# A change to a kernel

A Trainium2 kernel in raw Bass. Each change is traced through the code before it is run; then its result is given, and at the end why.

## The inputs

From the reference program:

~~~python
kernel_name = 'mk_gnn_resnorm_d1_gnn_r8_579c97'
_drawn_inputs = setup_inputs
def setup_inputs(seed: int=0):
    np.random.seed(seed)
    _w = jnp.asarray
    def _rec_inputs():
        import jax
        import jax.numpy as jnp
        _gk = jax.random.key(seed)
        x = -0.0001006 + 1 * jax.random.normal(jax.random.fold_in(_gk, 1), (6250, 96), jnp.float32)
        _s = jax.random.randint(jax.random.fold_in(_gk, 2), (50000,), 0, 6250, jnp.int32)
        _d = jax.random.randint(jax.random.fold_in(_gk, 3), (50000,), 0, 6250, jnp.int32)
        _loop = jnp.arange(6250, dtype=jnp.int32)
        src = jnp.concatenate([_s, _d, _loop])
        dst = jnp.concatenate([_d, _s, _loop])
        _o = jnp.argsort(dst, stable=True)
        src = src[_o]
        dst = dst[_o]
        return (x, src, dst)
    x, src, dst = _rec_inputs()
    def _L0_gnn_setup():
        import jax, jax.numpy as jnp
        import numpy as np
        N_NODES = 6250
        N_EDGES = 100000
        D_MODEL = 96
        HEADS = 4
        key = jax.random.key(seed)
        ks = jax.random.split(key, 6)
        scale = 1.0 / np.sqrt(D_MODEL)
        return {'embeds': jax.random.normal(ks[0], (N_NODES, D_MODEL), dtype=jnp.float32), 'qW': jax.random.normal(ks[1], (D_MODEL, D_MODEL), dtype=jnp.float32) * scale, 'kW': jax.random.normal(ks[2], (D_MODEL, D_MODEL), dtype=jnp.float32) * scale, 'vW': jax.random.normal(ks[3], (D_MODEL, D_MODEL), dtype=jnp.float32) * scale, 'rows': jax.random.randint(ks[4], (N_EDGES,), 0, N_NODES, dtype=jnp.int32), 'cols': jax.random.randint(ks[5], (N_EDGES,), 0, N_NODES, dtype=jnp.int32)}
    _L0_gnn_all = _L0_gnn_setup()
    _L0_gnn_in = {k: v for k, v in _L0_gnn_all.items() if k in ('qW', 'kW', 'vW')}
    del _L0_gnn_all
    return {'x': x, 'src': src, 'dst': dst, 'L0_gnn_qW': _L0_gnn_in['qW'], 'L0_gnn_kW': _L0_gnn_in['kW'], 'L0_gnn_vW': _L0_gnn_in['vW']}
def setup_inputs(seed=0):
    import zlib
    import numpy as np
    out = dict(_drawn_inputs(seed))
    spreads = {}
    factors = {}
    for name, (base, spread) in spreads.items():
        noise = np.random.default_rng([zlib.crc32(name.encode()), seed]).standard_normal(out[name].shape)
        drawn = base * np.exp(spread * noise) if base else spread * noise
        out[name] = jnp.asarray(drawn.astype(out[name].dtype))
    for name, factor in factors.items():
        out[name] = (out[name] * factor).astype(out[name].dtype)
    return out
~~~

## The kernel

This version passes the check below. Parts that the changes do not touch are left out, as marked.

~~~python
import concourse.bass as bass
from concourse import mybir
from contextlib import ExitStack
def gnn(nc, x, src, dst, qW, kW, vW, out):
    f32, i32, u16 = mybir.dt.float32, mybir.dt.int32, mybir.dt.uint16
    f16, bf16 = mybir.dt.float16, mybir.dt.bfloat16
    ALU = mybir.AluOpType
    ACT = mybir.ActivationFunctionType
    AX = mybir.AxisListType
    P = 128
    N, D = x.shape
    E = src.shape[0]
    HEADS = 4
    DH = D // HEADS
    NB = (N + P - 1) // P
    LASTB = N - (NB - 1) * P
    EP, EC = 125, E // 125
    assert EP * EC == E
    RW = D + HEADS
    U = 5
    R = 8
    SU = 10
    KD = 4
    L = 2
    LS = (3, 4, 4, 4, 4)
    Y = 6
    GC = [140, 110, 130, 160, 160, 150]
    G = len(GC)
    assert sum(GC) == EC and all(c % SU == 0 for c in GC)
    PAD = NB * (P - 1)
    TS, GT, left = [], [], 0
    for g, c in enumerate(GC):
        held = EP * c + left
        TS.append((EP * c + min(left, PAD) + PAD) // P)
        if g < G - 1:
            GT.append((held - PAD) // P // U * U)
            left = held - P * GT[g]
        else:
            alone = -(-(held // P) // U) * U
    PAIRS = -(-NB // 2)
    assert PAIRS % U == 0
    MT = 2 * PAIRS
    GT.append(MT + alone)
    XC = PAD // P + U
    GW = [t + XC for t in GT[:-1]] + GT[-1:]
    NCH = -(-max(TS) // P)
    IW = P * NCH + 1
    assert XC <= min(GT) and max(GW) <= 3 * P and NCH <= 4
    H = SU
    GK = [c // H for c in GC]
    ROUNDS = [[(k, min(k + 10, K)) for k in range(0, K, 10)] for K in GK]
    TV0 = [sum(len(r) for r in ROUNDS[:g]) for g in range(G + 1)]
    KMAX = max(GK)
    C0 = [sum(GC[:g]) for g in range(G + 1)]
    V0 = [c // SU for c in C0]
    B0 = [sum(GT[:g]) // U for g in range(G + 1)]
    T0 = [b * U for b in B0]
    NT, NBT = T0[G], B0[G]
    NG = NBT - PAIRS // U
    MB = B0[G - 1]
    CMAX, TMAX = max(GC), max(TS)
    assert TMAX + 1 <= 512 and P * TMAX < 1 << 16 and IW >= max(GW)
    PC = 7
    NPC = NB // PC
    assert NPC * PC == NB
    PLAN = []
    def gathered(n):
        if not isinstance(n, int) or n >= MB + MT // U:
            return n - PAIRS // U
        return n if n < MB else MB + (n - MB) // 2
    def last_use(k):
        if k < MB:
            return k
        return MB + 2 * (k - MB) + 1 if k < MB + PAIRS // U else k + PAIRS // U
    def plan_iters(m, count, units=()):
        units = list(units) + [()] * (count - len(units))
        PLAN.append(("iters", m, 0, units))
        return m + count
    def plan_last(m):
        looped = max(m, MB + MT // U + 1)
        PLAN.append(("iters", m, 0, [()] * (looped - m)))
        reps = max(0, NBT - L - looped) // R
        PLAN.append(("loop", looped, reps))
        PLAN.append(("iters", looped + reps * R, 0, [()] * (NBT + 2 - looped - reps * R)))
    def shares(count, parts):
        return [count * k // parts for k in range(parts + 1)]
    def plan():
        def rank(g):
            return ([f"mark{i}" for i in range(4)] + [f"tally{r}" for r in range(len(ROUNDS[g]))]
                    + ["pair0", "pair1", "pair2", "pay", "count", "base0", "base1", "bounds"]
                    + [f"sel{i}" for i in range(7)] + ["table", "tree", "own"])
        between = {"mark3": (("lift", 0), ("lift", 1), ("project", 0)),
                   f"tally{len(ROUNDS[0]) - 1}": (("lift", 2),), "count": (("project", 1),),
                   "bounds": (("lift", 3), ("project", 2), ("lift", 4), ("project", 3)),
                   "table": (("lift", 5), ("project", 4), ("lift", 6), ("project", 5), ("project", 6))}
        for name in rank(0):
            PLAN.append(("piece", name, 0))
            for piece, i in between.get(name, ()):
                PLAN.append(("piece", piece, i))
        PLAN.append(("sort", 0, V0[0], V0[1]))
        for name in ("choose", "lower", "differ", "turn", "choice", "pick"):
            PLAN.append(("piece", name, 0))
        m = -L
        for g in range(1, G):
            end = B0[g] - LS[g - 1]
            count = end - m - 2
            names = rank(g) + ["choose"]
            units = V0[g + 1] - V0[g] + 1
            ranked = round(count * (105 * GC[g] + 12000) / (365 * GC[g] + 12000))
            at = shares(len(names), ranked)
            for k in range(ranked):
                m = plan_iters(m, 1)
                for name in names[at[k]:at[k + 1]]:
                    PLAN.append(("piece", name, g))
            at = shares(units, count - ranked)
            PLAN.append(("iters", m, g, [tuple(range(V0[g] + a, V0[g] + b)) for a, b in zip(at, at[1:])]))
            PLAN.append(("piece", "lower", g))
            m = plan_iters(m + count - ranked, 1)
            for name in ("differ", "turn", "choice"):
                PLAN.append(("piece", name, g))
            m = plan_iters(m, 1)
            PLAN.append(("piece", "pick", g))
            assert m == end
        plan_last(m)
    plan()
    kv_dram = nc.dram_tensor("kv_table", [NB * P, 2 * D], f32).ap()
    with ExitStack() as ctx:
        def sb(name, shape, dt):
            return ctx.enter_context(nc.sbuf_tensor(name, shape, dt))
        def pb(name, shape, dt):
            return ctx.enter_context(nc.psum_tensor(name, shape, dt))
        def sem(name):
            return ctx.enter_context(nc.semaphore(name))
        iota_i = sb("iota_i", [P, IW], i32)
        iota_f = sb("iota_f", [P, IW], f32)
        iota_s = sb("iota_s", [P, P, SU], f16)
        pos_h = sb("pos_h", [EP, GC[0]], f16)
        iota_u = sb("iota_u", [P, NB], u16)
        part_i = sb("part_i", [P, 1], i32)
        part_f = sb("part_f", [P, 1], f32)
        ident_f = sb("ident_f", [P, P], f32)
        iota_t = sb("iota_t", [P, P, U], bf16)
        ident_bf = sb("ident_bf", [P, P], bf16)
        tri_h = sb("tri_h", [P, P], f16)
        ones_h = sb("ones_h", [P, P], f16)
        last_p = sb("last_p", [P, 1], f32)
        weigh_h = sb("weigh_h", [P, P], f16)
        rows_f = sb("rows_f", [P, 4], f32)
        times_f = sb("times_f", [P, 4], f32)
        plus_f = sb("plus_f", [P, 4], f32)
        ident_h = sb("ident_h", [P, P], f16)
        w_all = sb("w_all", [D, 3 * D], f32)
        xlast = sb("xlast", [P, D], f32)
        qt = sb("qt", [P, NB, D], f32)
        acc = sb("acc", [P, NB, RW], f32)
        src_i = sb("src_i", [EP, EC], i32)
        dst_i = sb("dst_i", [EP, EC], i32)
        tmp_i = sb("tmp_i", [EP, CMAX], i32)
        bin_u = sb("bin_u", [EP, CMAX], u16)
# ... lines 160 to 162 left out
        same_u = sb("same_u", [EP, CMAX], u16)
        steps_m = sb("steps_m", [P, max(NB * CMAX, 2 * NPC * PC * D)], f16)
        place_m = sb("place_m", [EP, max(14 * CMAX, 6 * P * SU)], u16)
        kst_m = sb("kst_m", [EP, NB * (KMAX + 2)], f16)
        kb_m = sb("kb_m", [EP, NB * (KMAX + 2)], u16)
# ... lines 168 to 183 left out
        after = sb("after", [NB, IW], f16)
        wafter = sb("wafter", [NB, max(GW)], f16)
        where = sb("where", [P, NCH], f32)
        whose = sb("whose", [P, NCH], f32)
        choice = sb("choice", [P, NCH, max(GW)], f16)
        broken = sb("broken", [P, NCH, NB], f16)
        goes_on = sb("goes_on", [NB, P * NCH], f16)
        dif = sb("dif", [P, 2, P * NCH], f16)
        turned = sb("turned", [P, 2, NCH, P], f16)
        part = sb("part", [NB, 2, P], f16)
# ... lines 194 to 198 left out
        LW = P * SU
        held_b = ps_b_m[0:EP, :].bitcast(f16)[:, 0:3 * CMAX].rearrange("p (i c) -> p i c", i=3)
        def payload(g):
            return [(held_b if g else held)[:, i, 0:GC[g]] for i in range(3)]
        lhs_m = place_m[:, 0:6 * LW].bitcast(f16)
        lhs_1 = lhs_m[:, 0:2 * LW].rearrange("p (i q c) -> p i q c", i=2, c=SU)
        lhs_a = lhs_m[:, 2 * LW:4 * LW].rearrange("p (i q c) -> p i q c", i=2, c=SU)
        lhs_b = lhs_m[:, 4 * LW:6 * LW].rearrange("p (i q c) -> p i q c", i=2, c=SU)
        theta = steps_m[0:EP, 0:2 * SU * (TMAX + 1)].rearrange("p (i c t) -> p i c t", i=2, c=SU)
        cum_a = sb("cum_a", [P, max(TMAX + 1, max(GT))], f32)
        cum_b = sb("cum_b", [P, TMAX + 1], f32)
        bits_a = sb("bits_a", [P, max(GT)], i32)
        bits_b = sb("bits_b", [P, max(GT)], i32)
        spread_f = cum_a
        flip = sb("flip", [EP, CMAX], i32)
# ... lines 214 to 239 left out
        CH = PC * D
# ... lines 241 to 244 left out
        def end_bufs(memory, first):
            return [memory[:, i * CH:(i + 1) * CH].rearrange("p (b d) -> p b d", d=D)
                    for i in range(first, first + NPC)]
        xe = end_bufs(steps_m[:, 0:2 * NPC * CH].bitcast(f32), 0)
        yout = end_bufs(kv_m, 0)
        PARTS = [(0, 1), (1, 3), (3, 5), (5, NPC)]
        HALF = 4
# ... lines 252 to 256 left out
        ps_p = ps_r + ps_t
        ps_last = [ps_r[(NBT - 1) % R % 2]] + ps_q + ps_t
        s_x = [sem(f"s_x{i}") for i in range(4)]
        s_xe = [sem(f"s_xe{i}") for i in range(NPC)]
# ... lines 261 to 268 left out
        s_wide = sem("s_wide")
        s_times = sem("s_times")
        s_xpad = sem("s_xpad")
        s_xt = sem("s_xt")
        s_xtc = sem("s_xtc")
        s_prj = sem("s_prj")
        s_prjc = sem("s_prjc")
        s_kvst = [sem(f"s_kvst{i}") for i in range(3)]
        s_qi = sem("s_qi")
        s_own = sem("s_own")
        s_mark = sem("s_mark")
        s_tally = sem("s_tally")
        s_tev = sem("s_tev")
        s_cnt = sem("s_cnt")
        s_pre = sem("s_pre")
        s_after = sem("s_after")
        s_tab = sem("s_tab")
        s_blk = sem("s_blk")
        s_pos = sem("s_pos")
        s_lhs_a = sem("s_lhs_a")
        s_lhs = sem("s_lhs")
        s_half = sem("s_half")
        s_one_lhs = sem("s_one_lhs")
        s_theta = sem("s_theta")
        s_bin = sem("s_bin")
        s_dif = sem("s_dif")
        s_turn = sem("s_turn")
        s_turned = sem("s_turned")
        s_pick = sem("s_pick")
        s_choose = sem("s_choose")
        s_part = sem("s_part")
        s_zero = sem("s_zero")
        s_cum = sem("s_cum")
        s_sorted = sem("s_sorted")
        s_acc0 = sem("s_acc0")
        s_kv = [sem(f"s_kv{i}") for i in range(R)]
        s_oneT = sem("s_oneT")
        s_one = sem("s_one")
        s_onf = sem("s_onf")
        s_ot = sem("s_ot")
        s_q = sem("s_q")
        s_prod = sem("s_prod")
        s_score = sem("s_score")
        s_clip = sem("s_clip")
        s_exp = sem("s_exp")
        s_wv = sem("s_wv")
        s_res = sem("s_res")
        s_acc = sem("s_acc")
        s_den = sem("s_den")
        s_div = sem("s_div")
        s_var = sem("s_var")
        s_std = sem("s_std")
        s_inv = sem("s_inv")
        s_y = sem("s_y")
        s_ylast = sem("s_ylast")
        s_bn = sem("s_bn")
        s_last = sem("s_last")
        s_out = sem("s_out")
        s_past = sem("s_past")
        def wait(eng, s, v):
            if not (isinstance(v, int) and v <= 0):
                eng.wait_ge(s, v)
        def follow(eng, tiles, unit, pieces):
            for what in PLAN:
                if what[0] == "piece":
                    if what[1] in pieces:
                        pieces[what[1]](what[2])
                elif what[0] == "sort":
                    sort_stretch(eng, unit, *what[1:4])
                elif what[0] == "iters":
                    _, m0, g, units = what
                    for k, vs in enumerate(units):
                        late = eng is nc.tensor
                        sorts = [(g, v - late, (v - late) % 2) for v in vs if V0[g] <= v - late < V0[g + 1]]
                        tiles(m0 + k, (m0 + k) % R, sorts if unit else ())
                elif what[2]:
                    _, m0, reps = what
                    with eng.Fori(0, reps, 1) as i:
                        for k in range(R):
                            tiles(i * R + (m0 + k), (m0 + k) % R, ())
        def sort_stretch(eng, unit, g, v0, v1):
            if not unit:
                return
            a = min(v1, v0 + 2)
            b = a + max(0, v1 - 1 - a) // 2 * 2
            for v in range(v0, a):
                unit(g, v, v % 2)
            if b > a:
                with eng.Fori(a, b - 1, 2) as i:
                    for k in range(2):
                        unit(g, i + k, (a + k) % 2)
            for v in range(b, v1):
                unit(g, v, v % 2)
        def sums_of(g):
            return (ps_a, ps_b) if g == 0 else (ps_a[:, 0:256], ps_a[:, 256:512])
        def there(n):
            return not isinstance(n, int) or 0 <= n < NBT
        def blocks_of(engine, n):
            return nc.values_load_multi_w_load_instructions(
                blk_s[0:1, bass.ds(n * U, U)], engines=[engine], min_val=0, max_val=NB - 1,
                skip_runtime_bounds_check_because="clamped when the table is made")[1]
        block = ctx.enter_context(nc.Block())
        @block.sync
        def _(sp):
            def load_x(i, to, slot_sem):
                n = PC if i < NPC - 1 else PC - 1
                sp.dma_start(to[:, 0:n, :],
                             x[i * PC * P:(i * PC + n) * P, :].rearrange("(b p) d -> p b d", p=P)).then_inc(slot_sem, 16)
            src_rows = src.rearrange("(p c) -> p c", c=EC)
            sp.dma_start(src_i[:, 0:GC[0]], src_rows[:, 0:GC[0]]).then_inc(s_src[0], 16)
            load_x(0, xc[:, 0], s_x[0])
            for i, w in enumerate((qW, kW, vW)):
                sp.dma_start(w_all[:, i * D:(i + 1) * D], w).then_inc(s_w, 16)
            load_x(1, xc[:, 1], s_x[1])
            sp.dma_start(dst_i[:, :], dst.rearrange("(p c) -> p c", c=EC)).then_inc(s_dst, 16)
            for i in (2, 3):
                load_x(i, xc[:, i], s_x[i])
            sp.wait_ge(s_xpad, 1)
            sp.dma_start(xlast[0:LASTB, :], x[(NB - 1) * P:N, :]).then_inc(s_xl, 16)
            sp.dma_start(src_i[:, GC[0]:EC], src_rows[:, GC[0]:EC]).then_inc(s_src[1], 16)
            kv_rows = kv_dram.rearrange("(i b p) d -> i p b d", p=P, b=PC)
            for i in range(NPC):
                if i + 4 < NPC:
                    sp.wait_ge(s_xt, 2 * i + 2)
                    load_x(i + 4, xc[:, i % 4], s_x[i % 4])
                sp.wait_ge(s_prjc, PC * (i + 1))
                sp.dma_start(kv_rows[i], stg[:, i % 3, :, D:3 * D]).then_inc(s_kvst[i % 3], 16)
            sp.wait_ge(s_bin, V0[G])
            for i in range(NPC):
                load_x(i, xe[i], s_xe[i])
            for i in range(NPC):
                sp.wait_ge(s_y, min(i, NPC - 2) + 1)
                wait(sp, s_ylast, i - (NPC - 3))
                if i < NPC - 1:
                    sp.dma_start(out[i * PC * P:(i + 1) * PC * P, :].rearrange("(b p) d -> p b d", p=P),
                                 yout[i]).then_inc(s_out, 16)
                else:
                    sp.dma_start(out[i * PC * P:(NB - 1) * P, :].rearrange("(b p) d -> p b d", p=P),
                                 yout[i][:, 0:PC - 1, :]).then_inc(s_out, 16)
                    sp.dma_start(out[(NB - 1) * P:N, :], yout[i][0:LASTB, PC - 1, :]).then_inc(s_out, 16)
            sp.wait_ge(s_out, 16 * (NPC + 1))
        @block.gpsimd
        def _(pool):
            nc.gpsimd.iota(iota_i[:, :], [[1, IW]], base=0, channel_multiplier=0).then_inc(s_iota, 1)
            nc.gpsimd.iota(part_i[:, :], [[1, 1]], base=0, channel_multiplier=1).then_inc(s_iota, 1)
            nc.gpsimd.memset(ones_h[:, :], 1.0).then_inc(s_iota, 1)
            nc.gpsimd.memset(xlast[:, :], 0.0).then_inc(s_xpad, 1)
            for k, (a, b) in enumerate(((P * 8 - 1, 0), (-P * 8, 1), (-P * 8, 0), (P * 8, 0))):
                nc.gpsimd.memset(times_f[:, k:k + 1], float(a))
                last = nc.gpsimd.memset(plus_f[:, k:k + 1], float(b))
            last.then_inc(s_times, 1)
            nc.gpsimd.memset(dif[:, :, :], 0.0).then_inc(s_zero, 1)
            def copy_q(i):
                pool.wait_ge(s_prjc, PC * (i + 1))
                nc.gpsimd.tensor_copy(qt[:, i * PC:(i + 1) * PC, :], stg[:, i % 3, :, 0:D]).then_inc(s_qi, 1)
            for i in range(NPC):
                copy_q(i)
            pool.wait_ge(s_prj, NB)
            nc.gpsimd.memset(acc[:, :, :], 0.0).then_inc(s_acc0, 1)
            for i in range(3):
                pool.wait_ge(s_kvst[i], 16 * ((NPC - i + 2) // 3))
            pool.wait_ge(s_qi, NPC)
            for g in range(G):
                pool.wait_ge(s_sorted, g + 1)
                for n in range(B0[g], B0[g + 1] if g < G - 1 else NG):
                    nm = n % R
                    if n >= R:
                        pool.wait_ge(s_wv, last_use(n - R) + 1)
                    if Y <= n < MB:
                        pool.wait_ge(s_res, last_use(n - Y) + 1)
                    pool.sem_inc(s_past, 1)
                    for u in range(U):
                        nc.gpsimd.indirect_dma_start(
                            kv[:, nm, u, :], None, kv_dram,
                            bass.IndirectOffsetOnAxis(ap=dst_s[:, n * U + u:n * U + u + 1], axis=0)
                        ).then_inc(s_kv[nm], 16)
            pool.wait_ge(s_bin, V0[G])
            for i in range(NPC):
# ... lines 447 to 452 left out
        def _(pe):
            def transpose_x(i):
                pe.wait_ge(s_x[i % 4], 16 * (i // 4 + 1))
                if i == 0:
                    pe.wait_ge(s_const, 1)
                if i == NPC - 1:
                    pe.wait_ge(s_xl, 16)
                for h, (a, b) in enumerate(((0, 4), (4, PC))):
                    wait(pe, s_xtc, 2 * i + h - 1)
                    for j in range(a, b):
                        xb = xlast[:, :] if i * PC + j == NB - 1 else xc[:, i % 4, j, :]
                        last = nc.tensor.transpose(ps_q[h][0:D, (j - a) * P:(j - a + 1) * P], xb, ident_f[:, :])
                    last.then_inc(s_xt, 1)
            def project(i):
                for j in range(PC):
                    b = i * PC + j
                    if j == 0 or j == 4:
                        pe.wait_ge(s_xtc, 2 * i + 1 + (j == 4))
                    if j == 0 and i == 0:
                        pe.wait_ge(s_w, 48)
                    wait(pe, s_prjc, b - 3)
                    nc.tensor.matmul(ps_p[b % 4][:, 0:3 * D], xT[i % 2][:, j, :], w_all[:, :],
                                     start=True, stop=True).then_inc(s_prj, 1)
            def tally(g, r):
                C, K = GC[g], GK[g]
# ... lines 478 to 489 left out
            def count(g):
                pe.wait_ge(s_cnt, g + 1)
                nc.tensor.matmul(ps_a[:, 0:NB], tri_h[0:EP, :], cnt[:, :], start=True, stop=True)
                nc.tensor.matmul(ps_a[:, 64:64 + NB], ones_h[0:EP, :], cnt[:, :],
                                 start=True, stop=True).then_inc(s_pre, 1)
            def table(g):
                w = GW[g] if g < G - 1 else alone
                pe.wait_ge(s_after, g + 1)
                nc.tensor.matmul(ps_a[:, 0:w], weigh_h[0:NB, :], wafter[:, 0:w], start=True, stop=g == 0)
                if g:
                    nc.tensor.matmul(ps_a[:, 0:XC], ones_h[0:1, :], over_b[0:1, :], start=False, stop=True)
                for k in range(NCH):
                    for i in range(2):
                        last = nc.tensor.matmul(ps_a[:, 480 + 2 * k:482 + 2 * k], after[:, k * P + i:(k + 1) * P + i],
                                                coef[:, 2 * i:2 * i + 2], start=i == 0, stop=i == 1)
                last.then_inc(s_tab, 1)
# ... lines 506 to 521 left out
            def pick(g):
                w, parts = GW[g], [(k, min(P, TS[g] - k * P)) for k in range(-(-TS[g] // P))]
                pe.wait_ge(s_choose, g + 1)
                for i, ps in enumerate((ps_a, ps_b)):
# ... lines 526 to 529 left out
                    if g:
                        at = 0 if g < G - 1 else MT
                        last = nc.tensor.matmul(ps[:, at:at + XC], ident_h[:, :], over[:, i, :], start=False, stop=True)
                    if g < G - 1:
# ... lines 534 to 537 left out
            def unit(g, v, vm):
                w = TS[g] + 1
                first = isinstance(v, int) and v == V0[g]
                last = isinstance(v, int) and v == V0[g + 1] - 1
                if first:
                    pe.wait_ge(s_blk, g + 1)
                pe.wait_ge(s_theta, v + 1)
                for to, lhs, s_made in zip(sums_of(g), (lhs_a, lhs_b), (s_lhs_a, s_lhs)):
                    pe.wait_ge(s_made, v + 1)
                    for j in range(SU):
                        steps = theta_d[:, vm, :, j] if g == 0 and j < KD else theta[:, vm, j, 0:w]
                        mm = nc.tensor.matmul(to[:, 0:w], lhs[:, vm, :, j], steps,
                                              start=first and j == 0 and (g == 0 or lhs is lhs_a),
                                              stop=last and j == SU - 1 and (g == 0 or lhs is lhs_b))
                    if last and lhs is lhs_a:
                        mm.then_inc(s_half, 1)
                mm.then_inc(s_bin, 1)
            def tiles(m, mm, sorts):
                n, nm = m + 1, (mm + 1) % R
                if there(n):
                    blks = blocks_of(mybir.EngineType.PE, n)
                    if isinstance(n, int) and n == 0:
                        pe.wait_ge(s_qi, NPC)
                    pe.wait_ge(s_oneT, n + 1)
                    wait(pe, s_prod, n - 1)
                    for u in range(U):
                        last = nc.tensor.matmul(ps_q[nm % 2][:, u * D:(u + 1) * D],
                                                onehT[:, nm % 2, u * P:(u + 1) * P],
                                                qt[:, bass.ds(blks[u], 1), :].rearrange("p a d -> p (a d)"),
                                                start=True, stop=True)
                    last.then_inc(s_q, 1)
                n, nm = m - 1, (mm - 1) % R
                if there(n):
                    pe.wait_ge(s_wv, n + 1)
                    pe.wait_ge(s_onf, n + 1)
                    wait(pe, s_acc, U * (n - 1))
                    for u in range(U):
                        final = isinstance(n, int) and n == NBT - 1
                        to = ps_last[u][:, 0:RW] if final else ps_r[nm % 2][:, u * RW:(u + 1) * RW]
                        last = nc.tensor.matmul(to, oneh[:, nm % 2, u, :], wv[:, nm % 2, u, :],
                                                start=True, stop=True)
                        if final:
                            last.then_inc(s_last, 1)
                    if not final:
                        last.then_inc(s_res, 1)
                n, nm = m + 2, (mm + 2) % R
                if there(n):
                    pe.wait_ge(s_one, n + 1)
                    wait(pe, s_oneT, n - 1)
                    for u in range(U):
                        last = nc.tensor.transpose(ps_t[nm % 2][:, u * P // 2:(u + 1) * P // 2].bitcast(bf16),
                                                   ohb[:, nm % 4, :, u], ident_bf[:, :])
                    last.then_inc(s_ot, 1)
                for sort in sorts:
                    unit(*sort)
            follow(pe, tiles, unit, {"lift": transpose_x, "project": project, "count": count, "table": table, "turn": turn, "choice": pick,
                                     **{f"tally{r}": lambda g, r=r: tally(g, r) for r in range(max(len(r) for r in ROUNDS))}})
        @block.scalar
        def _(act):
# ... lines 597 to 601 left out
            def copy_xt(i):
                for h, (a, b) in enumerate(((0, 4), (4, PC))):
                    act.wait_ge(s_xt, 2 * i + h + 1)
                    wait(act, s_prj, (i - 2) * PC + b)
                    nc.scalar.activation(xT[i % 2][:, a:b, :].rearrange("p b n -> p (b n)"),
                                         ps_q[h][0:D, 0:(b - a) * P], ACT.Copy).then_inc(s_xtc, 1)
            def project(i):
                if i >= 3:
                    act.wait_ge(s_qi, i - 2)
                    act.wait_ge(s_kvst[i % 3], 16 * (i // 3))
                for j in range(PC):
                    b = i * PC + j
                    act.wait_ge(s_prj, b + 1)
                    nc.scalar.activation(stg[:, i % 3, j, :], ps_p[b % 4][:, 0:3 * D],
                                         ACT.Copy).then_inc(s_prjc, 1)
            def unit(g, v, vm, halves=(0, 1)):
                if isinstance(v, int) and v == V0[g]:
                    act.wait_ge(s_pos, g + 1)
                if 0 in halves:
# ... lines 621 to 629 left out
            def tally(g, r):
                K = GK[g]
                a, b = ROUNDS[g][r]
                if r == 0:
                    wait(act, s_pos, g)
                act.wait_ge(s_tally, TV0[g] + r + 1)
                kst = kst_m[:, 0:NB * (K + 2)].rearrange("p (b k) -> p b k", b=NB)
                nc.scalar.activation(kst[:, :, 2 + a:2 + b],
                                     (ps_a, ps_b)[r % 2][0:EP, 0:NB * (b - a)].rearrange("p (b k) -> p b k", b=NB),
                                     ACT.Copy).then_inc(s_tev, 1)
            def lower(g):
                w = TS[g] + 1
                sums = sums_of(g)
                act.wait_ge(s_half, g + 1)
                wait(act, s_sorted, g)
                if g:
                    act.wait_ge(s_bin, V0[g + 1])
                nc.scalar.activation(cum_a[:, 0:w], sums[0][:, 0:w], ACT.Copy).then_inc(s_cum, 1)
                act.wait_ge(s_bin, V0[g + 1])
                nc.scalar.activation(cum_b[:, 0:w], sums[1][:, 0:w], ACT.Copy).then_inc(s_cum, 1)
            def turn(g):
                wait(act, s_pick, 2 * g)
                for i, ps in enumerate((ps_a, ps_b)):
                    act.wait_ge(s_turn, 2 * g + i + 1)
                    nc.scalar.activation(turned[:, i, :, :], ps[:, 0:P * NCH].rearrange("p (k n) -> p k n", n=P),
                                         ACT.Copy).then_inc(s_turned, 1)
            def tiles(m, mm, sorts):
                if sorts:
                    unit(*sorts[0], halves=(0,))
                n, nm = m, mm
                if there(n):
                    act.wait_ge(s_clip, n + 1)
                    nc.scalar.activation(wv[:, nm % 2, :, D:RW],
                                         clipped[:, nm % 2, :].rearrange("p (u h) -> p u h", h=HEADS),
                                         ACT.Exp).then_inc(s_exp, 1)
                n, nm = m + 2, (mm + 2) % R
                if there(n):
                    wait(act, s_q, n - 1)
                    act.wait_ge(s_ot, n + 1)
                    nc.scalar.activation(onehT[:, nm % 2, :], ps_t[nm % 2][:, 0:U * P // 2].bitcast(bf16),
                                         ACT.Copy).then_inc(s_oneT, 1)
                n, nm = m + 1, (mm + 1) % R
                if there(n):
                    wait(act, s_res, n - 1)
                    act.wait_ge(s_one, n + 1)
                    nc.scalar.activation(oneh[:, nm % 2, :, :], ohb[:, nm % 4, :, :].rearrange("p n u -> p u n"),
                                         ACT.Copy).then_inc(s_onf, 1)
                if sorts:
                    unit(*sorts[0], halves=(1,))
                for sort in sorts[1:]:
                    unit(*sort)
            follow(act, tiles, unit, {"lift": copy_xt, "project": project, "lower": lower, "turn": turn,
                                      **{f"tally{r}": lambda g, r=r: tally(g, r) for r in range(max(len(r) for r in ROUNDS))}})
            act.wait_ge(s_wv, NBT)
            def root(j):
                a, b = PARTS[j][0] * PC, PARTS[j][1] * PC
                act.wait_ge(s_var, j + 1)
                nc.scalar.activation(std[:, a:b], var[:, a:b], ACT.Sqrt).then_inc(s_std, 1)
# ... lines 688 to 699 left out
        def _(dve):
            own = [0]
            def link(ins):
                own[0] += 1
                ins.then_inc(s_own, 1)
                dve.wait_ge(s_own, own[0])
# ... lines 706 to 720 left out
            def group_views(g):
                C, K = GC[g], GK[g]
                return (C, steps_m[0:EP, 0:NB * C].rearrange("p (b c) -> p b c", b=NB),
                        place_m[:, 0:14 * C].rearrange("p (b c) -> p b c", c=C),
                        kst_m[:, 0:NB * (K + 2)].rearrange("p (b k) -> p b k", b=NB),
                        kb_m[:, 0:NB * (K + 2)].rearrange("p (b k) -> p b k", b=NB))
# ... lines 727 to 756 left out
            def pair(g, i):
                C, K = GC[g], GK[g]
                if i == 0:
                    link(nc.vector.tensor_scalar(rank_u[:, 0:K], bin_u[:, 0:K], 0.0, None, ALU.mult))
                for d in range(1 + 3 * i, 4 + 3 * i):
                    to = rank_u if d == 1 else same_u
                    link(nc.vector.tensor_tensor(to[:, d * K:C], bin_u[:, d * K:C], bin_u[:, 0:C - d * K],
                                                 ALU.is_equal))
                    if d > 1:
                        link(nc.vector.tensor_tensor(rank_u[:, d * K:C], rank_u[:, d * K:C], same_u[:, d * K:C],
                                                     ALU.add))
            def count(g):
                K = GK[g]
# ... lines 770 to 782 left out
                link(nc.vector.tensor_copy(need[:, :], need_i[:, :]))
                link(nc.vector.tensor_tensor_scan(tend, need[:, :], need[:, :], 0.0, ALU.add, ALU.max))
                link(nc.vector.tensor_tensor(start, tend, need[:, :], ALU.subtract))
                link(nc.vector.scalar_tensor_tensor(firstp[:, :], start, float(P), ps_a[:, 0:NB],
# ... lines 787 to 796 left out
            def bounds(g):
# ... lines 798 to 803 left out
                if g == G - 1:
# ... lines 805 to 808 left out
                    link(nc.vector.tensor_tensor(whole[:, :], need[:, :], bits, ALU.subtract))
                link(nc.vector.tensor_tensor_scan(wend, whole[:, :], whole[:, :], 0.0, ALU.add, ALU.max))
                link(nc.vector.tensor_tensor(diag[:, :, :], ends[:, :, :],
                                             ident_f[:, 0:NB].unsqueeze(1).to_broadcast([P, 4, NB]), ALU.mult))
# ... lines 813 to 825 left out
            def table(g):
# ... lines 827 to 830 left out
                else:
                    nc.vector.tensor_copy(blk_s[0:1, T0[g] + MT:NT], ps_a[0:1, 0:alone])
                    nc.vector.tensor_scalar(in_turns(blk_s[0:1, T0[g]:T0[g] + MT]), by_half(iota_f[0:1, 0:MT]),
                                            float(NB - 1), None, ALU.min)
                if g < G - 1:
# ... lines 836 to 842 left out
                if g == 0:
                    nc.vector.tensor_scalar(extra[:, :], wlast, float(-GT[g]), None, ALU.add)
                elif g < G - 1:
                    nc.vector.scalar_tensor_tensor(extra[:, :], wlast, float(-GT[g]), extra[:, :], ALU.add, ALU.add)
                nc.vector.tensor_scalar(whose[:, :], to[:, :, 1], float(-P * 8), None, ALU.add).then_inc(s_blk, 1)
                dve.wait_ge(s_blk, g + 1)
            def in_turns(a):
                return a.rearrange("p (q h r) -> p q h r", h=2, r=U)
            def by_half(a):
                return a.rearrange("p (q r h) -> p q h r", h=2, r=U)
            def choose(g):
                for k in range(-(-TS[g] // P)):
                    w, at = (GW[g], 0) if g < G - 1 else (alone, MT)
                    nc.vector.tensor_scalar(choice[:, k, at:at + w], iota_f[:, 0:w], where[:, k:k + 1], None,
                                            ALU.is_equal)
                    if g == G - 1:
                        nc.vector.tensor_scalar(in_turns(choice[:, k, 0:MT]), by_half(iota_f[:, 0:MT]),
                                                whose[:, k:k + 1], None, ALU.is_equal)
                    else:
# ... lines 862 to 866 left out
            def base(g, i):
                K = GK[g]
                n = 4 if K > 20 else 2
                for q in range(n * i // 2, n * (i + 1) // 2):
                    b0, b1 = NB * q // n, NB * (q + 1) // n
                    a, b = b0 * (K + 2), b1 * (K + 2)
                    link(nc.vector.tensor_tensor_scan(kb_m[:, a:b], kst_m[:, a:b], kst_m[:, a:b],
                                                      0.0 if b0 == 0 else endp[0:EP, b0 - 1:b0], ALU.add, ALU.max))
            def select(g, i):
                C, steps, pl, _, kb = group_views(g)
                K, n = GK[g], NB // 7
                bs = slice(n * i, n * (i + 1))
                to = pl[:, 0:n, :] if i == 0 else pl[:, n:2 * n, :]
                link(nc.vector.tensor_tensor(to.rearrange("p b (j k) -> p b j k", k=K),
                                             steps[:, bs, :].rearrange("p b (j k) -> p b j k", k=K),
                                             kb[:, bs, 1:K + 1].unsqueeze(2).to_broadcast([EP, n, H, K]), ALU.mult))
                if i:
                    link(nc.vector.tensor_tensor(pl[:, 0:n, :], pl[:, 0:n, :], pl[:, n:2 * n, :], ALU.add))
            def tree(g):
                C, _, pl, _, _ = group_views(g)
                for n, h in ((7, 3), (4, 2), (2, 1)):
                    link(nc.vector.tensor_tensor(pl[:, 0:h, :], pl[:, 0:h, :], pl[:, n - h:n, :], ALU.add))
# ... lines 889 to 905 left out
            def unit(g, v, vm, between=lambda i: None):
                if isinstance(v, int) and v == 0:
                    dve.wait_ge(s_wide, 1)
                wait(dve, s_bin, v - 1)
# ... lines 910 to 912 left out
                def spread(a):
                    return a[:, here].unsqueeze(1).to_broadcast([EP, P, SU])
                if g == 0:
                    nc.vector.tensor_tensor(theta_d[:, vm, :, :], iota_d[0:EP, :, :],
                                            pos_h[:, cols].unsqueeze(1).to_broadcast([EP, T1, SU])[:, :, 0:KD],
                                            ALU.is_le)
                wait(dve, s_lhs, v - 1)
                nc.vector.tensor_tensor(lhs_1[:, vm, :, :], iota_s[0:EP, :, :], spread(place),
                                        ALU.is_equal).then_inc(s_one_lhs, 1)
                between(0)
                dve.wait_ge(s_one_lhs, v + 1)
                nc.vector.tensor_tensor(lhs_a[:, vm, :, :], lhs_1[:, vm, :, :], spread(upper),
                                        ALU.mult).then_inc(s_lhs_a, 1)
                between(1)
                nc.vector.tensor_tensor(lhs_b[:, vm, :, :], lhs_1[:, vm, :, :], spread(lower),
                                        ALU.mult).then_inc(s_lhs, 1)
            def differ(g):
                T = TS[g]
                if g == 0:
                    dve.wait_ge(s_zero, 1)
                for i, cum in enumerate((cum_a, cum_b)):
                    dve.wait_ge(s_cum, 2 * g + i + 1)
                    nc.vector.tensor_tensor(dif[:, i, 0:T], cum[:, 0:T], cum[:, 1:T + 1],
                                            ALU.subtract).then_inc(s_dif, 1)
            def pick(g):
                T, t0 = GT[g], T0[g]
                to = loc_s[:, t0:t0 + T]
                a, b, pad = bits_a[:, 0:T], bits_b[:, 0:T], spread_f[:, 0:T]
                dve.wait_ge(s_pick, 2 * g + 1)
                link(nc.vector.tensor_copy(a, ps_a[:, 0:T]))
                at = iota_i[:, 0:T]
                link(nc.vector.tensor_scalar(at, a, 4, None, ALU.logical_shift_right))
                nc.vector.tensor_scalar(pad, at, 0.0, part_f[:, 0:1], ALU.is_equal, ALU.mult)
                nc.vector.tensor_copy(to, at)
                nc.vector.tensor_scalar(a, a, 14, 9, ALU.bitwise_and, ALU.logical_shift_left)
                dve.wait_ge(s_pick, 2 * g + 2)
                link(nc.vector.tensor_scalar(b, ps_b[:, 0:T], 0.5, None, ALU.mult))
                link(nc.vector.tensor_tensor(a, a, b, ALU.bitwise_or))
                if g == G - 1:
                    am, pm = in_turns(a[:, 0:MT]), in_turns(pad[:, 0:MT])
                    nc.vector.tensor_tensor(pm[:, :, 0, :], pm[:, :, 0, :], pm[:, :, 1, :], ALU.min)
                    link(nc.vector.tensor_tensor(am[:, :, 0, :], am[:, :, 0, :], am[:, :, 1, :], ALU.bitwise_or))
                    nc.vector.tensor_tensor(dst_s[:, t0:t0 + PAIRS].rearrange("p (q r) -> p q r", r=U),
                                            am[:, :, 0, :], pm[:, :, 0, :], ALU.add)
                    a, pad, t0, T = a[:, MT:], pad[:, MT:], t0 + PAIRS, alone
                nc.vector.tensor_tensor(dst_s[:, t0:t0 + T], a, pad, ALU.add).then_inc(s_sorted, 1)
                if g < G - 1:
                    for i, ps in enumerate((ps_a, ps_b)):
                        nc.vector.tensor_copy(over[:, i, :], ps[:, T:GW[g]])
                        last = nc.vector.tensor_copy(part[:, i, :], ps[0:NB, 3 * P:4 * P])
                    last.then_inc(s_part, 1)
                    dve.wait_ge(s_part, g + 1)
                dve.wait_ge(s_sorted, g + 1)
                if g == 0:
                    dve.wait_ge(s_acc0, 1)
            coming = {}
            def tiles(m, mm, sorts):
                def add_up(u):
                    n, nm = m - 2, (mm - 2) % R
                    if there(n):
                        wait(dve, s_acc, n * U + u)
                        from_ps = ps_r[nm % 2][:, u * RW:(u + 1) * RW]
                        if isinstance(n, int) and n == NBT - 1:
                            dve.wait_ge(s_last, u + 1)
                            from_ps = ps_last[u][:, 0:RW]
                        at = acc[:, bass.ds(blks[u], 1), :].rearrange("p a d -> p (a d)")
                        nc.vector.tensor_tensor(at, at, from_ps, ALU.add).then_inc(s_acc, 1)
                def build():
                    n, nm = m + 2, (mm + 2) % R
                    if there(n):
                        wait(dve, s_ot, n - 3)
                        wait(dve, s_onf, n - 3)
                        nc.vector.tensor_tensor(ohb[:, nm % 4, :, :], iota_t[:, :, :],
                                                loc_s[:, bass.ds(n * U, U)].unsqueeze(1).to_broadcast([P, P, U]),
                                                ALU.is_equal).then_inc(s_one, 1)
                def multiply():
                    n, nm = m, mm
                    if there(n):
                        k, km = gathered(n), (gathered(n) if isinstance(n, int) else nm - PAIRS // U) % R
                        dve.wait_ge(s_kv[km], (k - km) * (16 * U // R) + 16 * U)
                        dve.wait_ge(s_q, n + 1)
                        nc.vector.tensor_tensor(prod[:, nm % 2, :].rearrange("p (u d) -> p u d", u=U),
                                                ps_q[nm % 2][:, 0:U * D].rearrange("p (u d) -> p u d", u=U),
                                                kv[:, km, :, 0:D], ALU.mult).then_inc(s_prod, 1)
                def weigh():
                    n, nm = m - 1, (mm - 1) % R
                    if there(n):
                        km = (gathered(n) if isinstance(n, int) else nm - PAIRS // U) % R
                        dve.wait_ge(s_exp, n + 1)
                        nc.vector.tensor_tensor(
                            wv[:, nm % 2, :, 0:D].rearrange("p u (h d) -> p u h d", h=HEADS),
                            kv[:, km, :, D:2 * D].rearrange("p u (h d) -> p u h d", h=HEADS),
                            wv[:, nm % 2, :, D:RW].unsqueeze(3).to_broadcast([P, U, HEADS, DH]),
                            ALU.mult).then_inc(s_wv, 1)
                def reduce():
                    n, nm = m, mm
                    if there(n):
                        dve.wait_ge(s_prod, n + 1)
                        nc.vector.tensor_reduce(score[:, nm % 2, :],
                                                prod[:, nm % 2, :].rearrange("p (h d) -> p h d", d=DH),
                                                axis=AX.X, op=ALU.add).then_inc(s_score, 1)
                def clip():
                    n, nm = m, mm
                    if there(n):
                        dve.wait_ge(s_score, n + 1)
                        nc.vector.tensor_scalar(clipped[:, nm % 2, :], score[:, nm % 2, :], -10.0, 10.0,
                                                ALU.max, ALU.min).then_inc(s_clip, 1)
                blks = None
                if isinstance(m, int) and m >= NBT - 1:
                    if m == NBT - 1:
                        coming[m - 1] = blocks_of(mybir.EngineType.DVE, m - 1)
                        coming[m] = blocks_of(mybir.EngineType.DVE, m)
                    blks = coming[m - 2]
                    weigh()
                    if m - 2 < NBT - 1:
                        dve.wait_ge(s_res, m - 2 + 1)
                    for u in range(U):
                        add_up(u)
                    multiply()
                    reduce()
                    clip()
                    return
                if isinstance(m, int) and m == NBT - 2:
                    coming[m - 1] = blocks_of(mybir.EngineType.DVE, m - 1)
                multiply()
                weigh()
                if there(m - 2):
                    blks = blocks_of(mybir.EngineType.DVE, m - 2)
                    dve.wait_ge(s_res, m - 2 + 1)
                add_up(0)
                reduce()
                add_up(1)
                build()
                clip()
                add_up(2)
                if sorts:
                    unit(*sorts[0], between=lambda i: add_up(3 + i))
                    for sort in sorts[1:]:
                        unit(*sort)
                else:
                    add_up(3)
                    add_up(4)
            follow(dve, tiles, unit, {"count": count, "table": table, "own": own_position, "pay": pay,
                                      "bounds": bounds, "choose": choose, "differ": differ, "pick": pick,
                                      **{f"mark{i}": lambda g, i=i: mark(g, i) for i in range(4)},
                                      **{f"pair{i}": lambda g, i=i: pair(g, i) for i in range(3)},
                                      **{f"base{i}": lambda g, i=i: base(g, i) for i in range(2)},
                                      **{f"sel{i}": lambda g, i=i: select(g, i) for i in range(7)}, "tree": tree})
            dve.wait_ge(s_acc, NT)
            for a, b in ((0, PC), (PC, NB)):
                link(nc.vector.tensor_scalar(den[:, a:b, :], acc[:, a:b, D:RW], 1e-8, None, ALU.add))
                nc.vector.reciprocal(den[:, a:b, :], den[:, a:b, :]).then_inc(s_den, 1)
            def total(i):
                y = acc[:, i * PC:(i + 1) * PC, 0:D]
                nx = PC if i < NPC - 1 else PC - 1
                dve.wait_ge(s_xe[i], 16)
                dve.wait_ge(s_div, i + 1)
                last = nc.vector.scalar_tensor_tensor(y[:, 0:nx, :], xe[i][:, 0:nx, :], 2.0, y[:, 0:nx, :],
                                                      ALU.mult, ALU.add)
                if nx < PC:
                    last = nc.vector.scalar_tensor_tensor(y[:, nx, :], xlast[:, :], 2.0, y[:, nx, :],
                                                          ALU.mult, ALU.add)
                last.then_inc(s_two, 1)
# ... lines 1076 to 1079 left out
            def spread_of(j):
                a, b = PARTS[j][0] * PC, PARTS[j][1] * PC
                dve.wait_ge(s_bn, PARTS[j][1])
                nc.vector.tensor_tensor(var[:, a:b], stats[:, a:b, 2], stats[:, a:b, 5], ALU.add)
                nc.vector.tensor_tensor(both[:, a:b], stats[:, a:b, 1], stats[:, a:b, 4], ALU.add)
                link(nc.vector.tensor_tensor(apart[:, a:b], stats[:, a:b, 1], stats[:, a:b, 4], ALU.subtract))
                nc.vector.tensor_scalar(var[:, a:b], var[:, a:b], 1.0 / D, 1e-5, ALU.mult, ALU.add)
                link(nc.vector.scalar_tensor_tensor(apart[:, a:b], apart[:, a:b], 0.25, apart[:, a:b],
                                                    ALU.mult, ALU.mult))
                nc.vector.tensor_tensor(var[:, a:b], var[:, a:b], apart[:, a:b], ALU.add).then_inc(s_var, 1)
            def scale_of(j):
                a, b = PARTS[j][0] * PC, PARTS[j][1] * PC
                dve.wait_ge(s_std, j + 1)
                link(nc.vector.reciprocal(inv[:, a:b], std[:, a:b]))
                nc.vector.scalar_tensor_tensor(shift[:, a:b], both[:, a:b], -0.5, inv[:, a:b],
                                               ALU.mult, ALU.mult).then_inc(s_inv, 1)
# ... lines 1096 to 1114 left out
_INS = ['x', 'src', 'dst', 'L0_gnn_qW', 'L0_gnn_kW', 'L0_gnn_vW']
_OUTS = [((6250, 96), 'float32')]
def kernel(**inputs):
    import numpy as _np
    import concourse.bacc as _bacc
    from concourse import mybir as _mybir
    from concourse.bass_utils import run_bass_kernel_spmd as _run
    nc = _bacc.Bacc("TRN2", target_bir_lowering=False, num_devices=1)
    arrays, args = {}, []
    for name in _INS:
        a = _np.ascontiguousarray(inputs[name])
        arrays[f"in_{name}_dram"] = a
        args.append(nc.dram_tensor(f"in_{name}_dram", a.shape, _mybir.dt.from_np(a.dtype), kind="ExternalInput").ap())
    for i, (shape, dtype) in enumerate(_OUTS):
        dt = _mybir.dt.from_np(_np.dtype(dtype))
        args.append(nc.dram_tensor(f"out_{i}_dram", shape, dt, kind="ExternalOutput").ap())
    gnn(nc, *args)
    r = _run(nc, [arrays], core_ids=[0])
    got = tuple(r.results[0][f"out_{i}_dram"] for i in range(len(_OUTS)))
    return got[0]
~~~

## The check

Each version is built for the chip and then run in the instruction-level simulator with its race detector on. The run must end, and the outputs must be finite and agree with the reference within bounds. A version can fail by a data race, a semaphore race, a deadlock, NaN or inf, wrong values, a read of memory that it has not written, or a refusal by the build. The simulator fills memory that was never written with NaN and refuses most reads of bytes that still belong to an earlier tile.

## Change 1, to the kernel above

~~~diff
--- before.py
+++ after.py
@@ -18,12 +18,12 @@
     assert EP * EC == E
     RW = D + HEADS
     U = 5
-    R = 8
+    R = 12
     SU = 10
     KD = 4
     L = 2
-    LS = (3, 4, 4, 4, 4)
-    Y = 6
+    LS = (4, 6, 8, 8, 8)
+    Y = 10
     GC = [140, 110, 130, 160, 160, 150]
     G = len(GC)
     assert sum(GC) == EC and all(c % SU == 0 for c in GC)
~~~

### Trace

1. The diff has one hunk with three constants.
 - `R = 8` becomes 12: the slots of `kv`, the number of `s_kv` semaphores, the Fori stride, every `% R`, and the factor `16 * U // R`.
 - `LS` becomes (4, 6, 8, 8, 8): where each group's sort must end in the plan.
 - `Y = 6` becomes 10: the lag of the pool's `s_res` wait.

2. Sizes by hand: GC gives GT = 85, 110, 125, 155, 155, 250. So B0 = 0, 17, 39, 64, 95, 126, 176, with NBT = 176, MB = 126, PAIRS = 25, NG = 171. max(TS) = 253, NCH = 2, GW ends in 250 and IW = 257. The asserts on these do not use R, LS or Y.

3. Do the new LS values break the plan? The ends are 13, 33, 56, 87, 118, and the counts are 13, 18, 21, 29, 29. For g = 1, ranked = round(13 * 23550 / 52150) = 6, leaving 7 iterations for 12 units, at most two each. For g = 4, 12 are ranked and 17 remain for 17 units. `assert m == end` holds. At m = end - 1 the furthest build is n = m + 2 = B0[g] - LS + 1, inside tables already sorted. This closes.

4. Does the Fori still index correctly? `looped` = max(118, 137) = 137, and reps = (176 - 2 - 137) // 12 = 3, covering m = 137..172. The furthest n is 174, below NBT. The tail runs 173..177. Since 12 is a multiple of 2 and of 4, `nm % 2` and `nm % 4` stay consistent. `ps_last` uses 175 % 12 % 2 = 1, the bank that the last parity expects. This closes.

5. Can the pool deadlock or overwrite a slot? For n >= 12 it waits for `s_wv` at `last_use(n - R) + 1`. For n = 12 that is 1, the `weigh` of tile 0, the last reader of slot 0. The paired group maps k = 126 to use 127, and n = 138 waits for 128, after both uses. The `s_res` wait at n = 10 asks for 1, produced by the PE without needing gather 10. No cycle appears, and slot reuse is guarded.

6. Space: `kv` needs 12 * 5 * 192 * 4 = 46080 bytes per partition, against 30720. The growth is 15360 bytes. The declaration of `kv_m` and several other buffers are left out, so the total cannot be formed.

7. Does the reader's wait still match the increments? Each gathered batch k issues five DMAs, each `.then_inc(s_kv[nm], 16)`, so 80 per round of a slot. `multiply` waits with `(k - km) * (16 * U // R) + 16 * U`. With R = 8 the factor was 80 // 8 = 10, exact, and k - km = 8q gave 80q + 80. With R = 12 it is 80 // 12 = 6, truncated from 6.67.
 - k = 0..11: threshold 80, needed 80.
 - k = 12 (q = 1): threshold 72 + 80 = 152, needed 160. If increments arrive in whole 16s, 144 falls short and 160 is required; counted singly, 152 leaves eight outstanding.
 - k = 24 (q = 2): threshold 224, needed 240. Four of the five gathers of that round reach 224.
 - k = 120 (q = 10): threshold 800, needed 880. Ten earlier rounds already give 800, so the wait needs nothing from this round.
 - k = 170 (q = 14): threshold 1088, needed 1200.

8. Does anything else order the fifth gather before the read? `multiply` also waits for `s_q`, a PE product from `qt` and `onehT`, which does not depend on `kv`. For the gathers, `s_sorted` concerns the offsets only. `weigh` waits for `s_exp`, a chain from the same `multiply`. The pool's own waits hold issue, not completion. The Trainium skill page on DMA states that only the full count means all data landed and that two DMAs on the same queue are not ordered. So at k = 24 the DVE read of `kv[:, 0, :, 0:D]` is unordered with the write of one of `kv[:, 0, u, :]`.

9. The symbolic loop has the same fault: k - km is a multiple of 12 times the same factor 6.

10. Ranking: the short wait in `multiply` holds on every schedule from q = 2, well before the output. It leaves a read and a gather's write to one SBUF slot unordered. The same shortfall could be reported as a semaphore wait that different gathers can meet, or appear as stale values, but the memory conflict is its direct consequence. The unsummed space is a lesser possibility. The forecast is a data race on `kv`.

Verdict before the run: it fails with a data race (chance of passing: 4 in 100).

### Result

The version failed with a semaphore race.

~~~text
SemaphoreRace: DVE (I-19018) waits for semaphore $157 s_kv0 >= 152, which can be met part-way through Pool (I-345) (incremented it to 96), Pool (I-348) (incremented it to 112), Pool (I-351) (incremented it to 128), Pool (I-354) (incremented it to 144), Pool (I-357) (incremented it to 160): on hardware the wait may pass before all of it has landed.
~~~

## Trying a fix

Step 7 found this: the message's 152 on `s_kv0` is its k = 12 threshold, short of 160, which the fifth Pool increment reaches. `16 * U // R` must go: the wait needs whole rounds times `16 * U`, also in the Fori, where `follow` knows the round.

~~~diff
--- before.py
+++ after.py
@@ -329,4 +329,5 @@
             if not (isinstance(v, int) and v <= 0):
                 eng.wait_ge(s, v)
+        lap_at = [0]
         def follow(eng, tiles, unit, pieces):
             for what in PLAN:
@@ -346,4 +347,5 @@
                     with eng.Fori(0, reps, 1) as i:
                         for k in range(R):
+                            lap_at[0] = i + (m0 + k - PAIRS // U) // R
                             tiles(i * R + (m0 + k), (m0 + k) % R, ())
         def sort_stretch(eng, unit, g, v0, v1):
@@ -990,5 +992,6 @@
                     if there(n):
                         k, km = gathered(n), (gathered(n) if isinstance(n, int) else nm - PAIRS // U) % R
-                        dve.wait_ge(s_kv[km], (k - km) * (16 * U // R) + 16 * U)
+                        lap = k // R if isinstance(n, int) else lap_at[0]
+                        dve.wait_ge(s_kv[km], lap * (16 * U) + 16 * U)
                         dve.wait_ge(s_q, n + 1)
                         nc.vector.tensor_tensor(prod[:, nm % 2, :].rearrange("p (u d) -> p u d", u=U),
~~~

For k = 12 the wait becomes 160, and in the Fori it is (i + 11) * 80 + 80, since 132..143 all divide to 11. Each value equals a full count of one slot's rounds, and `last_use(n - R)` orders the next round behind it. The build already held the larger `kv`. The symbolic sum and product follow forms used elsewhere. The remaining risk is a later fault in left-out lines that the early stop hid. Chance of passing: 80 in 100.

The patched version passed the check.

The run confirms that whole-round thresholds close the race with `R`, `LS` and `Y` kept; the patched version was not run on a chip. The patch cures the fault, adds no order beyond the batch being read, and gives up nothing of the change. Another place to mend is `R = 16`, where 80 // 16 = 5 is exact, at the price of four more slots; it was not run, and the left-out declarations do not show whether it fits.

## Why change 1 failed

A wait on a DMA semaphore must ask for the full count of the batch it covers. The Trainium skill's page on DMA bandwidth and descriptors gives the reason: for a SWDGE DMA each of the 16 DMA engines posts its own +1, and only the full count means that all data landed. Before the change the rounds were exact, since `R = 8` divides 80.

A chip is exposed to harm too: with the short threshold of 152, eight engine completions may be missing when `kv[:, km, :, 0:D]` is read. Not run on a chip.

The trace in hindsight. Step 7 found the arithmetic but left its meaning open: "If increments arrive in whole 16s, 144 falls short and 160 is required; counted singly, 152 leaves eight outstanding". Step 8 cited the page on full counts, yet applied it to k = 24 and not to the earlier k = 12.

Step 10 then dated the fault "from q = 2" and ranked the data race first. The earliest short wait is at q = 1. Since 152 − 144 = 8 is no whole increment of 16, that wait can be met part-way through a DMA's increment, which is a semaphore race. The printed `.then_inc(s_kv[nm], 16)` and the page's per-engine +1 settled this before the run.

The thresholds at k = 24, 120 and 170 recount correctly, and the missing order at k = 24 is a real consequence of the same line. Step 9 rightly extended the fault to the symbolic loop, and the patched version mends both forms.

To carry over. When a slot count divides into a semaphore threshold, recompute the first reuse of a slot: check that the division is exact, and if the threshold is no multiple of 16 on a DMA semaphore, expect a part-way wait before any later data race. A multiple of 16 below the full count of the batch is short as well.
